# A change to a kernel

A Trainium2 kernel in raw Bass. Each change is traced through the code before it is run; then its result is given, and at the end why.

## The inputs

From the reference program:

~~~python
kernel_name = 'mk_vit_tower_d2_tok_img512_r4_5cd7cf'
~~~

The reference program's inputs, by name, type and shape:

~~~text
x: float32 [16, 1, 128, 128]
L0_tok_W1_w: float32 [128, 256]
L0_tok_W1_b: float32 [128]
L0_tok_W1_sw: float32 [128, 256]
L0_tok_W1_sb: float32 [128]
L0_tok_W2_w: float32 [128, 256]
L0_tok_W2_b: float32 [128]
L0_tok_W2_sw: float32 [128, 256]
L0_tok_W2_sb: float32 [128]
L0_tok_W3_w: float32 [128, 128]
L0_tok_W3_b: float32 [128]
L0_tok_eps_in1: float32 [256]
L0_tok_eps_out1: float32 [128]
L0_tok_eps_in2: float32 [256]
L0_tok_eps_out2: float32 [128]
L0_attn_qkv: float32 [128, 3, 8, 64]
L0_attn_q_bias: float32 [8, 64]
L0_attn_positional: float32 [64, 8, 64]
L0_attn_out_w: float32 [512, 128]
L0_attn_out_b: float32 [128]
L0_ffn_Wg: float32 [128, 8]
L0_ffn_bg: float32 [8]
L0_ffn_W1: float32 [8, 128, 512]
L0_ffn_b1: float32 [8, 512]
L0_ffn_W2: float32 [8, 512, 128]
L0_ffn_b2: float32 [8, 128]
L1_ffn_Wg: float32 [128, 8]
L1_ffn_W1: float32 [8, 128, 256]
L1_ffn_b1: float32 [8, 256]
L1_ffn_W2: float32 [8, 256, 128]
L1_ffn_b2: float32 [8, 128]
~~~

## The kernel

This version passes the check below. Parts that the changes do not touch are left out, as marked.

~~~python
import numpy as np
import concourse.bass as bass
from concourse import mybir
from contextlib import ExitStack
F32 = mybir.dt.float32
F32R = mybir.dt.float32r
BF16 = mybir.dt.bfloat16
ALU = mybir.AluOpType
ACT = mybir.ActivationFunctionType
AX = mybir.AxisListType
P = 128
B, L, X = 16, 64, 128
TOK = B * L
NT = TOK // P
HALF = TOK // 2
TH = NT // 2
KT = 2
HEADS, HD = 8, 64
NP = HEADS // 2
FREQS = 64
E0, F0 = 8, 512
FT = F0 // P
E1, F1 = 8, 256
CAP = L * 2 // E1
SLOT = 2 * CAP
EPS = 1e-5
E_CAP = float(np.exp(40.0))
MASKED = -1000.0 * HD ** 0.5
NREL = 4
NS = NREL + 2
EO, EI, EOC, BIAS = 0, 256, 260, 262
W3, B3, OB, QB, WO, BG, WG0, WG1 = 0, 128, 256, 384, 388, 900, 908, 916
SMALL = 924
IDENT, PE_, SINS, REV, SLOTS, CONSTS = 0, 128, 256, 320, 328, 360
RAW0 = F0 + FT * X
RAW1 = F1 + 2 * X + 2 + 1
def qkv_bank(n):
    return (0, 1, 2, 3, 5, 6)[n % 6] if n < 12 else (4, 5, 6, 7, 2, 3)[n % 6]
def tower(nc, x_cols, tok_w, tok_eps, qkv_w, pos_w, small, consts, moe0, moe0_b1, moe0_b2, moe1, rel_dram, comb_dram, out):
    names = ["dve_step", "in_tok_w0", "in_tok_w1", "in_eps", "in_x0", "in_x1", "in_small", "in_consts", "in_qkv", "in_pos", "in_moe1",
             "idle_made", "table", "pads_made", "pads_out", "block_zeros", "half_made", "zeros_made",
             "eps_abs", "eps_sqrt", "eps_sign", "eps_root", "noise_outer", "noisy_w", "noisy_b", "pe_bias", "out_bias",
             "gate_full", "inner_full", "gate", "gate_cap", "gate_exp", "gate_log", "gate_sum", "gate_sigmoid",
             "gated_inner", "mixed", "embed_full", "h_ready",
             "ln_stats", "ln_moments", "ln_eps", "ln_rstd", "ln_out",
             "turned", "xt_hi", "xt_lo", "qkv_w_hi", "qkv_w_lo",
             "qkv_full", "q_even", "q_odd", "k_ready", "v_ready", "v_ready_act", "emb_full", "emb_ready",
             "scores_full", "pos_ready", "qk_ready", "rel_added", "row_max", "shifted", "probs", "prob_sum",
             "prob_rsum", "normed", "probs_turned", "probs_t", "heads_full", "heads_t", "mixed_full", "h1_ready",
# ... lines 50 to 57 left out
    with ExitStack() as ctx:
        S = {n: ctx.enter_context(nc.semaphore(n)) for n in names}
        for n in range(NREL):
            for kind in ("rel_out", "rel_in"):
                S[kind, n] = ctx.enter_context(nc.semaphore(f"{kind}{n}"))
        for n in range(2):
            for kind in ("in_raw", "in_b1", "in_b2", "in_comb"):
                S[kind, n] = ctx.enter_context(nc.semaphore(f"{kind}{n}"))
        def sb(where, name, *shape, dt=F32):
            return where.enter_context(nc.sbuf_tensor(name, [P, *shape], dt))
        banks = ctx.enter_context(nc.psum_tensor("banks", [P, 8, 512], F32))
# ... lines 69 to 93 left out
        spare = sb(ctx, "spare", 4)
        s_prob = sb(ctx, "s_prob", NT, P)
        ident = cst[:, IDENT:IDENT + P]
        with ExitStack() as tok:
# ... lines 98 to 101 left out
            bn = sb(tok, "bn", 2)
            gate = sb(tok, "gate", 2, HALF)
            u = sb(tok, "u", 2, HALF)
            softplus = sb(tok, "softplus", 2, HALF)
            inner = sb(tok, "inner", 2, HALF)
            mixed = sb(tok, "mixed", 2, HALF)
        with ExitStack() as att:
            k_emb = sb(att, "k_emb", NP, B + 1, L)
            v_sb = sb(att, "v_sb", NT, HEADS * HD)
            score = sb(att, "score", NS, NP, 2, L)
            probs_t = sb(att, "probs_t", 2, NP, P)
            heads_t = sb(att, "heads_t", 2, NP, P)
            q_block = sb(att, "q_block", NP, B, 2, L)
            qw_hi = sb(att, "qw_hi", 3 * HEADS * HD, dt=F32R)
            qw_lo = sb(att, "qw_lo", 3 * HEADS * HD, dt=F32R)
            qw = sb(att, "qw", 3 * HEADS * HD)
            pw = sb(att, "pw", HEADS * HD)
            pos_sb = sb(att, "pos_sb", NREL, 2, L, NP)
            rel_sb = sb(att, "rel_sb", NREL, 2, L, NP)
            pads = sb(att, "pads", 2, L * NP)
            srow = sb(att, "srow", 3, NT, 8)
        u1_hi = sb(ctx, "u1_hi", E1, F1, dt=F32R)
# ... lines 124 to 153 left out
        def read_rel(sp, t):
            n, k = t % NREL, t // NREL
            sp.wait_ge(S["rel_out", n], 16 * (k + 1))
            if k:
                sp.wait_ge(S["rel_added"], t - NREL + 1)
            for n2 in range(2):
                sp.dma_start(rel_sb[n2 * L:(n2 + 1) * L, n].rearrange("p b c n -> p b (c n)"),
                             bass.AP(tensor=rel_dram.tensor, offset=n * P * 1024 + n2 * L * 1024 + (L - 1) * NP,
                                     ap=[[1024 - NP, L], [512, 2], [1, 256]])).then_inc(S["rel_in", n], 16)
        @block.sync
        def _(sp):
# ... lines 165 to 170 left out
            sp.dma_start(pw[0:FREQS], pos_w).then_inc(S["in_pos"], 16)
            sp.dma_start(qw[:], qkv_w).then_inc(S["in_qkv"], 16)
            sp.dma_start(sml[:], small).then_inc(S["in_small"], 16)
            for e in range(2):
# ... lines 175 to 183 left out
            def write_rel(t):
                n, k = t % NREL, t // NREL
                sp.wait_ge(S["pos_ready"], t + 1)
                if k:
                    sp.wait_ge(S["rel_in", n], 32 * k)
                sp.dma_start(bass.AP(tensor=rel_dram.tensor, offset=n * P * 1024, ap=[[1024, P], [512, 2], [1, 256]]),
                             pos_sb[:, n].rearrange("p b c n -> p b (c n)")).then_inc(S["rel_out", n], 16)
            for t in range(2):
                write_rel(t)
            for t in range(2):
                read_rel(sp, t)
            for t in range(2, NREL):
                write_rel(t)
                read_rel(sp, t)
            for t in range(NREL, NT):
                write_rel(t)
                if t > NREL:
                    read_rel(sp, t - 1)
            read_rel(sp, NT - 1)
            for e in (2, 3):
                sp.wait_ge(S["w_lo"], e - 1)
                sp.dma_start(raw[e % 2][:], moe0[e]).then_inc(S["in_raw", e % 2], 16)
            sp.wait_ge(S["combT"], 1)
            sp.dma_start(comb_dram, comb_t[0:NT * E0]).then_inc(S["comb_out"], 16)
            sp.wait_ge(S["comb_out"], 16)
            for e in range(E0):
                if e >= 2:
                    sp.wait_ge(S["silu"], 8 * (e - 1))
                    sp.dma_start(b1[e % 2][:], moe0_b1[e]).then_inc(S["in_b1", e % 2], 16)
                    if 4 <= e + 1 < E0:
                        sp.wait_ge(S["w_lo"], e)
                        sp.dma_start(raw[(e + 1) % 2][:], moe0[e + 1]).then_inc(S["in_raw", (e + 1) % 2], 16)
                    sp.wait_ge(S["y_scaled"], 2 + 2 * (e - 1))
                    sp.dma_start(b2s[e % 2][:], moe0_b2[e]).then_inc(S["in_b2", e % 2], 16)
                sp.dma_start(comb_bc[e % 2][:], bass.AP(tensor=comb_dram.tensor, offset=e * TOK, ap=[[0, P], [1, TOK]]))\
                    .then_inc(S["in_comb", e % 2], 16)
            out_v = out.rearrange("(t b) l x -> (b l) t x", b=2)
            for c in range(2):
                sp.wait_ge(S["h4_ready"], c + 1)
                sp.dma_start(out_v[:, c * TH:(c + 1) * TH], h_a[:, c * TH:(c + 1) * TH]).then_inc(S["out_done"], 16)
            sp.wait_ge(S["out_done"], 32)
        @block.gpsimd
        def _(pool):
            pool.memset(mhalf[:], -0.5).then_inc(S["half_made"], 1)
            def rstd_of(k, c):
                cols = slice(c * TH, (c + 1) * TH)
                n = 2 * k + c
                pool.wait_ge(S["ln_moments"], TH * (n + 1))
                pool.tensor_scalar(var_eps[:, k, cols], mv[:, k, cols, 1], EPS, None, ALU.add).then_inc(S["ln_eps"], 1)
                pool.wait_ge(S["ln_eps"], n + 1)
                pool.tensor_tensor(rstd[:, k, cols], var_eps[:, k, cols], mhalf[:, cols], ALU.pow).then_inc(S["ln_rstd"], 1)
            pool.wait_ge(S["half_made"], 1)
            for n2 in range(2):
                rows = slice(n2 * L, (n2 + 1) * L)
                if n2:
                    pool.wait_ge(S["block_zeros"], 1)
                pool.memset(q_block[rows, :, :, 1 - n2, :].rearrange("p n b i -> p (n b) i"), 0.0).then_inc(S["block_zeros"], 1)
            pool.wait_ge(S["block_zeros"], 2)
            pool.wait_ge(S["in_consts"], 16)
            pool.wait_ge(S["in_small"], 16)
            pool.tensor_tensor(pe_b3[:], cst[:, PE_:PE_ + X], sml[:, B3:B3 + X], ALU.add).then_inc(S["pe_bias"], 1)
            pool.wait_ge(S["qkv_w_hi"], 1)
            pool.tensor_tensor(qw_lo[:], qw[:], qw_hi[:].bitcast(F32), ALU.subtract).then_inc(S["qkv_w_lo"], 1)
            pool.memset(s_prob[:], 0.0).then_inc(S["zeros_made"], 1)
            for c in range(2):
                rstd_of(0, c)
            pool.wait_ge(S["h_ready"], 2)
            for t in range(NT):
                pool.tensor_tensor(h_b[:, t], h_a[:, t], sml[:, OB:OB + X], ALU.add).then_inc(S["out_bias"], 1)
            def low_weights(e, j):
                pool.wait_ge(S["w_hi"], e + 1)
                pool.tensor_tensor(w_lo[j][:], raw[j][:], w_hi[j][:].bitcast(F32), ALU.subtract)\
                    .then_inc(S["w_lo"], 1)
            for e in range(2):
                low_weights(e, e)
            for t in range(NT):
                a = score[:, t % NS].rearrange("p n b j -> p (n b) j")
                if t == 6:
                    rstd_of(1, 0)
                pool.wait_ge(S["prob_rsum"], t + 1)
                pool.tensor_tensor(a, a, srow[:, 2, t].unsqueeze(2).broadcast_to([P, 8, L]), ALU.mult)\
                    .then_inc(S["normed"], 1)
            rstd_of(1, 1)
            def accumulate(e, c):
                pool.wait_ge(S["y_scaled"], 2 + 2 * e + c + 1)
                pool.wait_ge(S["acc"], 2 + 2 * e + c)
                pool.tensor_tensor(acc[:, c], acc[:, c], scaled[:, c], ALU.add).then_inc(S["acc"], 1)
            pool.wait_ge(S["acc_start"], 2)
            pool.nop().then_inc(S["acc"], 2)
            with pool.Fori(0, 3) as i:
                for j in (1, 0):
                    low_weights(2 * i + (3 - j), 1 - j)
                    for c in range(2):
                        accumulate(2 * i + (1 - j), c)
            for c in range(2):
                accumulate(6, c)
            accumulate(7, 0)
            for c in range(2):
                rstd_of(2, c)
            pool.wait_ge(S["u1_hi"], 1)
            pool.tensor_tensor(u1_lo[:], m1[:, :, 0:F1], u1_hi[:].bitcast(F32), ALU.subtract).then_inc(S["u1_lo"], 1)
            for c in range(2):
                rstd_of(3, c)
            for c in range(2):
                tiles = slice(c * TH, (c + 1) * TH)
                pool.wait_ge(S["xn_hi"], c + 1)
                pool.tensor_tensor(xn_lo[:, tiles], xn[:, tiles], xn_hi[:, tiles].bitcast(F32), ALU.subtract)\
                    .then_inc(S["xn_lo"], 1)
            for g in range(4):
                pool.wait_ge(S["onehot"], g + 1)
                pool.tensor_tensor(gated[:, 2 * g:2 * g + 2].rearrange("p t e s -> p (t e) s"),
                                   onehot[:, 2 * g:2 * g + 2].rearrange("p t e s -> p (t e) s").bitcast(F32),
                                   choice[:, 2, 2 * g:2 * g + 2].rearrange("p t e -> p (t e)").unsqueeze(2)
                                   .broadcast_to([P, 2 * E1, SLOT]), ALU.mult).then_inc(S["gated"], 1)
        @block.scalar
        def _(act):
            act.wait_ge(S["eps_abs"], 1)
            act.activation(eps_f[:, 2], eps_f[:, 0], ACT.Sqrt).then_inc(S["eps_sqrt"], 1)
            act.wait_ge(S["in_eps"], 16)
            act.activation(eps_f[:, 1], eps[:, 0:BIAS], ACT.Sign).then_inc(S["eps_sign"], 1)
            act.wait_ge(S["half_made"], 1)
            act.activation(spare[:, 3:4], mhalf[:, 0:1], ACT.Exp).then_inc(S["table"], 1)
            act.wait_ge(S["noisy_b"], 1)
            for c in range(2):
                act.wait_ge(S["gate_full"], c + 1)
                act.activation(u[:, c], bank[2 * c][:], ACT.Exp, bias=bn[:, 0:1]).then_inc(S["gate_exp"], 1)
            for c in range(2):
                act.wait_ge(S["gate_cap"], c + 1)
                act.activation(softplus[:, c], u[:, c], ACT.Ln, bias=1.0, scale=0.5).then_inc(S["gate_log"], 1)
            for c in range(2):
                act.wait_ge(S["gate_sum"], c + 1)
                act.activation(u[:, c], softplus[:, c], ACT.Sigmoid).then_inc(S["gate_sigmoid"], 1)
            act.wait_ge(S["in_qkv"], 16)
            act.activation(qw_hi[:], qw[:], ACT.Copy).then_inc(S["qkv_w_hi"], 1)
            def turned_hi(n, b, cols):
                act.wait_ge(S["turned"], n + 1)
                act.activation(xt_hi[:, cols], bank[b][:], ACT.Copy).then_inc(S["xt_hi"], 1)
            def copy_qk(c):
                for np_ in range(NP):
                    n = 12 * c + np_
                    act.wait_ge(S["qkv_full"], n + 1)
                    act.activation(q_block[0:L, np_, c * 8:(c + 1) * 8, 0, :],
                                   bank[qkv_bank(n)][0:L].rearrange("p (b i) -> p b i", b=8), ACT.Identity,
                                   bias=sml[0:L, QB + np_:QB + np_ + 1]).then_inc(S["q_even"], 1)
                if c:
                    copy_scores(2)
                for np_ in range(NP):
                    n = 12 * c + NP + np_
                    act.wait_ge(S["qkv_full"], n + 1)
                    act.activation(k_emb[:, np_, c * 8:(c + 1) * 8].rearrange("p b i -> p (b i)"), bank[qkv_bank(n)][:], ACT.Copy)\
                        .then_inc(S["k_ready"], 1)
            def copy_scores(t):
                both = banks[:, 2 * (t % 2):2 * (t % 2) + 2].rearrange("p h (m s j) -> p (h m) s j", m=4, s=2)
                act.wait_ge(S["scores_full"], t + 1)
                if t >= NREL:
                    act.wait_ge(S["rel_out", t % NREL], 16 * (t // NREL))
                act.activation(pos_sb[:, t % NREL].rearrange("p b c n -> p n b c"),
                               both[:, :, 1].rearrange("p (n b) c -> p n b c", n=NP), ACT.Copy).then_inc(S["pos_ready"], 1)
                if t >= NS:
                    act.wait_ge(S["probs_turned"], t - NS + 1)
                act.activation(score[:, t % NS].rearrange("p n b j -> p (n b) j"), both[:, :, 0], ACT.Copy)\
                    .then_inc(S["qk_ready"], 1)
            def exps(t):
                act.wait_ge(S["shifted"], t + 1)
                a = score[:, t % NS].rearrange("p n b j -> p (n b j)")
                act.activation(a, a, ACT.Exp, scale=HD ** -0.5).then_inc(S["probs"], 1)
            for c in range(2):
                act.wait_ge(S["ln_stats"], (c + 1) * TH)
                act.activation(h_a[:, c * TH:(c + 1) * TH].rearrange("p t x -> p (t x)"), bank[5 + c][:], ACT.Copy)\
                    .then_inc(S["h_ready"], 1)
            turned_hi(0, 7, slice(0, HALF))
            copy_qk(0)
            act.wait_ge(S["in_small"], 16)
            act.activation(wg_hi[:], sml[:, WG0:WG0 + E0], ACT.Copy).then_inc(S["gate_w_hi"], 1)
            for e in range(2):
                act.wait_ge(S["in_raw", e], 16)
                act.activation(w_hi[e][:], raw[e][:], ACT.Copy).then_inc(S["w_hi"], 1)
            turned_hi(1, 4, slice(HALF, TOK))
            for t in range(2):
                copy_scores(t)
            copy_qk(1)
            exps(0)
            copy_scores(3)
            for t in range(2):
                act.wait_ge(S["qkv_full"], 12 + 2 * NP + t + 1)
                act.activation(v_sb[:, TH + t], bank[qkv_bank(12 + 2 * NP + t)][:], ACT.Copy).then_inc(S["v_ready_act"], 1)
            for t in range(NT + 1):
                if t >= 1:
                    act.wait_ge(S["probs_turned"], t)
                    if t >= 3:
                        act.wait_ge(S["heads_full"], t - 2)
                    act.activation(probs_t[:, (t - 1) % 2].rearrange("p n j -> p (n j)"), bank[4][:], ACT.Copy)\
                        .then_inc(S["probs_t"], 1)
                if t == NT - 1:
# ... lines 378 to 384 left out
                if t >= 1:
# ... lines 386 to 388 left out
                    for b2 in range(2):
                        act.activation(heads_t[:, (t - 1) % 2, :, b2 * L:(b2 + 1) * L],
                                       bank[5 + b2][:, 0:NP * L].rearrange("p (n i) -> p n i", n=NP), ACT.Copy)\
                            .then_inc(S["heads_t"], 1)
            def silus(e, c, j, first=False):
                if c == 0:
                    act.wait_ge(S["in_b1", j], 8 * (e - j) + 16)
                for ft in range(FT):
                    n = 8 * e + 4 * c + ft
                    act.wait_ge(S["p1_full"], n + 1)
                    if not first:
                        act.wait_ge(S["h_lo"], n - 3)
                    act.activation(hid[:, ft], bank[ft][:], ACT.Silu, bias=b1[j][:, ft:ft + 1]).then_inc(S["silu"], 1)
            def high_weights(e, j):
                act.wait_ge(S["in_raw", j], 8 * (e - j) + 16)
                act.wait_ge(S["y_full"], 2 * e)
                act.activation(w_hi[j][:], raw[j][:], ACT.Copy).then_inc(S["w_hi"], 1)
            act.wait_ge(S["mixed_full"], NT)
            silus(0, 0, 0, first=True)
            turned_hi(3, 7, slice(HALF, TOK))
            for c in range(2):
                act.wait_ge(S["h1_turned"], c + 1)
                act.activation(acc[:, c], bank[5 + c][:], ACT.Copy).then_inc(S["acc_start"], 1)
            silus(0, 1, 0)
            act.wait_ge(S["router"], 1)
            act.activation(rt[:, 9, 0:NT], rt[:, 8, 0:NT], ACT.Tanh, scale=0.5).then_inc(S["router"], 1)
            act.wait_ge(S["combT_full"], 1)
            act.activation(comb_t[0:NT * E0], bank[5][0:NT * E0, 0:P], ACT.Copy).then_inc(S["combT"], 1)
            silus(1, 0, 1)
            with act.Fori(0, 3) as i:
# ... lines 419 to 424 left out
            act.wait_ge(S["in_moe1"], 16)
            act.activation(u1_hi[:], m1[:, :, 0:F1], ACT.Copy).then_inc(S["u1_hi"], 1)
            def copy_turned(n, b, c):
                act.wait_ge(S["turned"], n + 1)
                act.activation(x4t[:, c * TH:(c + 1) * TH].rearrange("p t j -> p (t j)"), bank[b][:], ACT.Copy)\
                    .then_inc(S["x4t"], 1)
            for c in range(2):
                act.wait_ge(S["ln_stats"], 2 * NT + (c + 1) * TH)
                act.activation(h_a[:, c * TH:(c + 1) * TH].rearrange("p t x -> p (t x)"), bank[4 + c][:], ACT.Copy)\
                    .then_inc(S["h2_ready"], 1)
            for c in range(2):
                copy_turned(4 + c, 6 + c, c)
            act.wait_ge(S["zeros_made"], 1)
            for c in range(2):
                tiles = slice(c * TH, (c + 1) * TH)
                act.wait_ge(S["self_shift"], c + 1)
                for b2 in range(2):
                    rows = slice(b2 * L, (b2 + 1) * L)
                    act.activation(s_prob[rows, tiles, b2 * L:(b2 + 1) * L], s_shift[rows, tiles], ACT.Exp)\
                        .then_inc(S["self_probs"], 1)
            for c in range(2):
                act.wait_ge(S["self_turned"], c + 1)
                act.activation(s_pt[:, c * TH:(c + 1) * TH].rearrange("p t j -> p (t j)"), bank[2 + c][:], ACT.Copy)\
                    .then_inc(S["self_pt"], 1)
            for c in range(2):
                copy_turned(6 + c, c, c)
            def high_tokens(c):
                tiles = slice(c * TH, (c + 1) * TH)
                act.wait_ge(S["ln_out"], 3 * NT + (c + 1) * TH)
                act.activation(xn_hi[:, tiles], xn[:, tiles], ACT.Copy).then_inc(S["xn_hi"], 1)
            high_tokens(0)
            act.wait_ge(S["choice"], 1)
            act.activation(choice[:, 1], choice[:, 0], ACT.Exp).then_inc(S["choice"], 1)
            high_tokens(1)
            act.wait_ge(S["choice_turned"], 1)
            act.activation(st[0:NT * E1, 0], bank[3][0:NT * E1, 0:P], ACT.Copy).then_inc(S["choice_t"], 1)
            act.activation(spare[:, 1:2], mhalf[:, 0:1], ACT.Gelu).then_inc(S["table"], 1)
            for g in range(4):
                act.wait_ge(S["gather_full"], g + 1)
                act.activation(xg_hi[:, :, 2 * g:2 * g + 2].rearrange("p e t s -> p t e s"),
                               bank[4 + g][:].rearrange("p (t e s) -> p t e s", t=2, e=E1), ACT.Copy)\
                    .then_inc(S["xg_hi"], 1)
            def copy_y(eg):
                act.wait_ge(S["y_turned"], 2 * eg + 1)
                act.activation(y_nat[:, 0:TH, eg], bank[6][:].rearrange("p (t x) -> p t x", t=TH), ACT.Copy)\
                    .then_inc(S["y_ready0"], 1)
            for e in range(E1):
                act.wait_ge(S["e1_full"], e + 1)
                if e >= 2:
                    act.wait_ge(S["e1_y_full"], e - 1)
                for ft in range(2):
                    act.activation(hmid[:, e % 2, ft], bank[e % 2][:, ft * NT * SLOT:(ft + 1) * NT * SLOT], ACT.Gelu,
                                   bias=m1[:, e, RAW1 - 3 + ft:RAW1 - 2 + ft]).then_inc(S["gelu"], 1)
                if e == 5:
                    copy_y(0)
            copy_y(1)
        @block.tensor
        def _(pe):
            mm = pe.matmul
            def three(out_, l_hi, l_lo, r_hi, r_lo, start=True, stop=True):
                mm(out_, l_hi, r_hi, start=start, stop=False)
                mm(out_, l_hi, r_lo, start=False, stop=False)
                return mm(out_, l_lo, r_hi, start=False, stop=stop)
            def turn(k, c, b, src):
                for t in range(TH):
                    pe.wait_ge(S["ln_out"], (2 * k + c) * TH + t + 1)
                    last = pe.transpose(bank[b][:, t * P:(t + 1) * P], src[:, c * TH + t], ident)
                last.then_inc(S["turned"], 1)
            def keep_busy(n, b):
                for _ in range(n):
                    mm(bank[b][:], idle[:, 0:P], idle[:], start=True, stop=True)
            pe.wait_ge(S["idle_made"], 1)
            keep_busy(10, 7)
            for layer, full in ((0, "gate_full"), (1, "inner_full")):
                pe.wait_ge(S["noisy_w"], layer + 1)
                for c in range(2):
                    pe.wait_ge(S["in_x0"] if c == 0 else S["in_x1"], 16)
                    for kt in range(KT):
                        last = mm(bank[2 * c + layer][:], wn[:, layer, kt], x_in[:, c, kt], start=kt == 0, stop=kt == KT - 1)
                    last.then_inc(S[full], 1)
            pe.wait_ge(S["in_pos"], 16)
            pe.wait_ge(S["in_consts"], 16)
            for np_ in range(NP):
                last = mm(bank[4][:, np_ * L:(np_ + 1) * L], pw[0:FREQS, np_ * P:(np_ + 1) * P],
                          cst[0:FREQS, SINS:SINS + L], start=True, stop=True)
            last.then_inc(S["emb_full"], 1)
            keep_busy(10, 7)
            pe.wait_ge(S["pe_bias"], 1)
            for c in range(2):
                for t in range(TH):
                    mm(bank[5 + c][:, t * P:(t + 1) * P], ident, pe_b3[:], start=t == 0, stop=False)
            pe.wait_ge(S["in_small"], 16)
            for c in range(2):
                pe.wait_ge(S["mixed"], c + 1)
                for t in range(TH):
                    last = mm(bank[5 + c][:, t * P:(t + 1) * P], mixed[:, c, t * P:(t + 1) * P], sml[:, W3:W3 + X],
                              start=False, stop=t == TH - 1)
                last.then_inc(S["embed_full"], 1)
            def project(c):
                cols = slice(c * HALF, (c + 1) * HALF)
                pe.wait_ge(S["qkv_w_lo"], 1)
                pe.wait_ge(S["xt_lo"], c + 1)
                for m in range(12):
                    n = 12 * c + m
                    qkv_bank_free(n)
                    if m < 8:
                        w = slice(m * P, (m + 1) * P)
                        last = three(bank[qkv_bank(n)][:], qw_hi[:, w], qw_lo[:, w], xt_hi[:, cols], xt_lo[:, cols])
                    else:
                        x_ = slice(c * HALF + (m - 8) * P, c * HALF + (m - 7) * P)
                        w = slice(8 * P, 12 * P)
                        last = three(bank[qkv_bank(n)][:], xt_hi[:, x_], xt_lo[:, x_], qw_hi[:, w], qw_lo[:, w])
                    last.then_inc(S["qkv_full"], 1)
                    if c and m in (3, 7):
                        scores(2 + m // 7)
            def qkv_bank_free(n):
                if n < 12:
                    if n in (4, 5):
                        pe.wait_ge(S["h_ready"], n - 3)
                    if n >= 6:
                        wait_item(n - 6)
                else:
                    m = n - 12
                    if m in (0, 3):
                        pe.wait_ge(S["xt_lo"], 2 if m == 0 else 1)
                    elif m in (4, 5):
                        pe.wait_ge(S["pos_ready"], 2)
                        pe.wait_ge(S["qk_ready"], 2)
                    elif m in (10, 11):
                        pe.wait_ge(S["pos_ready"], 4)
                        pe.wait_ge(S["qk_ready"], 4)
                    else:
                        wait_item({1: 10, 2: 11}[m] if m < 6 else n - 6)
            def wait_item(n):
                c, m = n // 12, n % 12
                if m < 4:
                    pe.wait_ge(S["q_even"], 4 * c + m + 1)
                    pe.wait_ge(S["q_odd"], 4 * c + m + 1)
                elif m < 8:
                    pe.wait_ge(S["k_ready"], 4 * c + m - 3)
                elif c and m < 10:
                    pe.wait_ge(S["v_ready_act"], m - 7)
                else:
                    pe.wait_ge(S["v_ready"], 4 * c + m - 7 - 2 * c)
            def scores(t):
# ... lines 570 to 573 left out
                if t == 0:
                    pe.wait_ge(S["emb_ready"], 1)
                    pe.wait_ge(S["block_zeros"], 2)
                for item in {0: (6, 7), 1: (8, 9), 3: (16, 17), 5: (22, 23)}.get(t, ()):
                    wait_item(item)
                if t >= 2:
                    pe.wait_ge(S["pos_ready"], t - 1)
                    pe.wait_ge(S["qk_ready"], t - 1)
                for np_ in range(NP):
                    for b2 in range(2):
                        img = 2 * t + b2
                        o = (np_ % 2 * 2 + b2) * P
                        last = mm(bank[2 * (t % 2) + np_ // 2][:, o:o + P], q_block[:, np_, img].rearrange("p n i -> p (n i)"),
                                  k_emb[:, np_, img::B - img], start=True, stop=True)
                last.then_inc(S["scores_full"], 1)
            keep_busy(10, 7)
            turn(0, 0, 7, xn)
            keep_busy(6, 0)
            project(0)
            pe.wait_ge(S["emb_ready"], 1)
            turn(0, 1, 4, xn)
            scores(0)
# ... lines 596 to 610 left out
            for t in range(NT + 2):
# ... lines 612 to 614 left out
                if 1 <= t <= NT:
# ... lines 616 to 618 left out
                    else:
                        pe.wait_ge(S["probs_t"], t - 1)
                    for np_ in range(NP):
                        last = pe.transpose(bank[4][:, np_ * P:(np_ + 1) * P],
                                            score[:, (t - 1) % NS, np_].rearrange("p b j -> p (b j)"), ident)
# ... lines 624 to 626 left out
                if 2 <= t:
# ... lines 628 to 630 left out
                    else:
                        pe.wait_ge(S["h1_ready"], t - 2)
                    for np_ in range(NP):
                        last = mm(bank[7][:, 0:X], heads_t[:, (t - 2) % 2, np_], sml[:, WO + np_ * X:WO + (np_ + 1) * X],
                                  start=np_ == 0, stop=np_ == NP - 1)
                    last.then_inc(S["mixed_full"], 1)
                if t == NT:
                    pe.wait_ge(S["qk_ready"], NT)
                    turn(1, 0, 2, xn)
                if 1 <= t <= NT:
# ... lines 641 to 649 left out
                    for b2 in range(2):
                        keys = slice(b2 * L, (b2 + 1) * L)
                        for np_ in range(NP):
                            for n2 in range(2):
                                h = 2 * np_ + n2
# ... lines 655 to 658 left out
            def down(e, c, j, first=False):
                if first:
                    pe.wait_ge(S["acc_start"], 2)
                pe.wait_ge(S["y_scaled"], 2 * e + c + 1)
                for ft in range(FT):
                    pe.wait_ge(S["h_lo"], 8 * e + 4 * c + ft + 1)
                    w = slice(F0 + ft * X, F0 + (ft + 1) * X)
                    last = three(bank[6 + c][:], w_hi[j][:, w], w_lo[j][:, w], hid_hi[:, c, ft], hid_lo[:, c, ft],
                                 start=ft == 0, stop=ft == FT - 1)
                last.then_inc(S["y_full"], 1)
            pe.nop().then_inc(S["y_full"], 2)
            up(0, 0, 0, first=True, parts=(1, 2, 3))
            def turn_h1(c):
                pe.wait_ge(S["h1_ready"], (c + 1) * TH)
                pe.wait_ge(S["heads_t"], 2 * NT)
                for t in range(TH):
                    last = pe.transpose(bank[5 + c][:, t * P:(t + 1) * P], h_b[:, c * TH + t], ident)
                last.then_inc(S["h1_turned"], 1)
            pe.wait_ge(S["gate_w_lo"], 1)
            for t in range(NT):
                if t == TH:
# ... lines 680 to 683 left out
                    pe.wait_ge(S["silu"], 1)
                    keep_busy(5, 0)
                    pe.wait_ge(S["xt_lo"], 4)
                w = slice(t * P, (t + 1) * P)
# ... lines 688 to 706 left out
            def tile_of(src, t):
                return src[:, t // TH, t % TH * P:(t % TH + 1) * P]
# ... lines 709 to 720 left out
            def self_scores(c):
                pe.wait_ge(S["x4t"], c + 1)
                for t in range(c * TH, (c + 1) * TH):
                    for b2 in range(2):
                        img = slice((2 * t + b2) * L, (2 * t + b2 + 1) * L)
                        o = t % TH * L
                        last = mm(bank[c][b2 * L:(b2 + 1) * L, o:o + L], x4f[:, img], x4f[:, img], start=True, stop=True)
                last.then_inc(S["self_full"], 1)
            keep_busy(7, 0)
            turn(2, 0, 6, xn)
            keep_busy(2, 0)
            turn(2, 1, 7, xn)
            keep_busy(2, 0)
            self_scores(0)
            self_scores(1)
            keep_busy(3, 6)
            for c in range(2):
                pe.wait_ge(S["self_probs"], 2 * c + 2)
                for t in range(TH):
                    last = pe.transpose(bank[2 + c][:, t * P:(t + 1) * P], s_prob[:, c * TH + t], ident)
                last.then_inc(S["self_turned"], 1)
            for c in range(2):
# ... lines 743 to 747 left out
            def choose(c):
                pe.wait_ge(S["x4t"], 2 + c + 1)
                for t in range(c * TH, (c + 1) * TH):
                    last = mm(bank[2][:, t * E1:(t + 1) * E1], x4t[:, t], sml[:, WG1:WG1 + E1], start=True, stop=True)
                return last
            keep_busy(20, 6)
            turn(3, 0, 0, xn)
            turn(3, 1, 1, xn)
            choose(0)
            choose(1).then_inc(S["choice_full"], 1)
            keep_busy(7, 6)
            pe.wait_ge(S["choice"], 3)
            pe.transpose(bank[3][0:NT * E1, 0:P], choice[:, 2].rearrange("p t e -> p (t e)"), ident)\
                .then_inc(S["choice_turned"], 1)
            keep_busy(11, 6)
            pe.wait_ge(S["top"], 1)
            pe.transpose(bank[2][:, 0:NT * E1], st[0:NT * E1, 5], ident[0:NT * E1, 0:NT * E1]).then_inc(S["slots_turned"], 1)
            keep_busy(4, 7)
            for t in range(NT):
                pe.wait_ge(S["onehot"], 1 + t // 2)
# ... lines 768 to 773 left out
            def turn_gates(g):
                pe.wait_ge(S["gated"], g + 1)
                pe.wait_ge(S["onehot"], 4)
                if g >= 2:
                    pe.wait_ge(S["c_ready"], g - 1)
                for k in range(4):
                    t, eg = 2 * g + k // 2, k % 2
                    last = pe.transpose(bank[2 + g % 2][:, k * P:(k + 1) * P],
                                        gated[:, t, eg * 4:(eg + 1) * 4].rearrange("p e s -> p (e s)"), ident)
                last.then_inc(S["c_turned"], 1)
            def up1(e):
                if e >= 2:
                    pe.wait_ge(S["gelu"], 2 * e - 2)
                for ft in range(2):
                    w = slice(ft * P, (ft + 1) * P)
                    last = three(bank[e % 2][:, ft * NT * SLOT:(ft + 1) * NT * SLOT], u1_hi[:, e, w], u1_lo[:, e, w],
                                 xg_hi[:, e].rearrange("p t s -> p (t s)"), xg_lo[:, e].rearrange("p t s -> p (t s)"))
                last.then_inc(S["e1_full"], 1)
            def down1(e):
                pe.wait_ge(S["gelu"], 2 * e + 2)
                if e >= 2:
                    pe.wait_ge(S["e1_y"], e - 1)
                for ft in range(2):
                    last = mm(bank[4 + e % 2][:, 0:NT * SLOT], m1[:, e, F1 + ft * X:F1 + (ft + 1) * X],
                              hmid[:, e % 2, ft], start=ft == 0, stop=ft == 1)
                last.then_inc(S["e1_y_full"], 1)
            def turn_y(eg):
                pe.wait_ge(S["e1_y"], 4 * (eg + 1))
                for c in range(2):
                    if eg:
                        pe.wait_ge(S["y_ready0"] if c == 0 else S["y_ready1"], 1)
                    for t in range(TH):
                        last = pe.transpose(bank[6 + c][:, t * P:(t + 1) * P],
                                            y_g[:, c * TH + t, eg * 4:(eg + 1) * 4].rearrange("p e s -> p (e s)"), ident)
                    last.then_inc(S["y_turned"], 1)
            def combine(eg, c):
                pe.wait_ge(S["y_ready0"] if c == 0 else S["y_ready1"], eg + 1)
                pe.wait_ge(S["c_ready"], 4)
                for t in range(TH):
                    tt = c * TH + t
                    last = mm(bank[2 + c][:, t * P:(t + 1) * P], c_mat[:, tt, eg], y_nat[:, tt, eg],
                              start=eg == 0 and t == 0, stop=eg == 1 and t == TH - 1)
                return last
            turn_gates(0)
            turn_gates(1)
            pe.wait_ge(S["u1_lo"], 1)
            pe.wait_ge(S["xg_lo"], 4)
            up1(0)
            for e in range(E1):
                if e + 1 < E1:
                    up1(e + 1)
                if e < 2:
                    turn_gates(2 + e)
                down1(e)
                if e == 4:
                    turn_y(0)
                if e in (5, 6):
                    combine(0, e - 5)
            keep_busy(2, 0)
            turn_y(1)
            for c in range(2):
                combine(1, c).then_inc(S["h4_full"], 1)
        @block.vector
        def _(dve):
            steps = [0]
            def link(ins):
                steps[0] += 1
                ins.then_inc(S["dve_step"], 1)
                dve.wait_ge(S["dve_step"], steps[0])
            dve.memset(idle[:], 0.0).then_inc(S["idle_made"], 1)
            dve.memset(pads[:], MASKED).then_inc(S["pads_made"], 1)
            dve.wait_ge(S["in_eps"], 16)
            dve.scalar_tensor_tensor(out=eps_f[:, 0], in0=eps[:, 0:BIAS], scalar=-1.0, in1=eps[:, 0:BIAS], op0=ALU.mult, op1=ALU.max)\
               .then_inc(S["eps_abs"], 1)
            dve.wait_ge(S["eps_sign"], 1)
            dve.wait_ge(S["eps_sqrt"], 1)
            dve.tensor_tensor(eps_f[:, 0], eps_f[:, 1], eps_f[:, 2], ALU.mult).then_inc(S["eps_root"], 1)
            dve.wait_ge(S["eps_root"], 1)
            for layer in range(2):
                dve.wait_ge(S["in_tok_w0"] if layer == 0 else S["in_tok_w1"], 16)
                for kt in range(KT):
                    ei = EI + 2 * layer + kt
                    dve.scalar_tensor_tensor(out=outer[:, layer, kt], in0=tw[:, 2 * layer + 1, kt],
                                             scalar=eps_f[:, 0, ei:ei + 1], in1=eps_f[:, 0, layer * P:(layer + 1) * P],
                                             op0=ALU.mult, op1=ALU.mult).then_inc(S["noise_outer"], 1)
                b = BIAS + 2 * layer
                dve.scalar_tensor_tensor(out=bn[:, layer:layer + 1], in0=eps[:, b + 1:b + 2],
                                         scalar=eps_f[:, 0, EOC + layer:EOC + layer + 1], in1=eps[:, b:b + 1],
                                         op0=ALU.mult, op1=ALU.add).then_inc(S["noisy_b"], 1)
                dve.wait_ge(S["noise_outer"], 2 * layer + 2)
                dve.tensor_tensor(wn[:, layer], tw[:, 2 * layer], outer[:, layer], ALU.add).then_inc(S["noisy_w"], 1)
            for c in range(2):
                dve.wait_ge(S["gate_exp"], c + 1)
                dve.tensor_scalar(u[:, c], u[:, c], E_CAP, None, ALU.min).then_inc(S["gate_cap"], 1)
                dve.wait_ge(S["noisy_b"], 1)
                dve.wait_ge(S["gate_full"], c + 1)
                dve.tensor_scalar(gate[:, c], bank[2 * c][:], bn[:, 0:1], None, ALU.add).then_inc(S["gate"], 1)
            dve.wait_ge(S["noisy_b"], 2)
            for c in range(2):
                dve.wait_ge(S["gate"], c + 1)
                dve.wait_ge(S["inner_full"], c + 1)
                dve.scalar_tensor_tensor(out=inner[:, c], in0=bank[2 * c + 1][:], scalar=bn[:, 1:2], in1=gate[:, c],
                                         op0=ALU.add, op1=ALU.mult).then_inc(S["gated_inner"], 1)
            for c in range(2):
                dve.wait_ge(S["gate_log"], c + 1)
                dve.tensor_tensor(softplus[:, c], softplus[:, c], gate[:, c], ALU.add).then_inc(S["gate_sum"], 1)
            dve.wait_ge(S["noisy_w"], 2)
            dve.wait_ge(S["gate_sum"], 2)
            dve.wait_ge(S["emb_full"], 1)
            dve.tensor_copy(k_emb[:, :, B], bank[4][:, 0:NP * L].rearrange("p (n v) -> p n v", n=NP)).then_inc(S["emb_ready"], 1)
            for c in range(2):
                dve.wait_ge(S["gate_sigmoid"], c + 1)
                dve.wait_ge(S["gated_inner"], c + 1)
                dve.tensor_tensor(mixed[:, c], inner[:, c], u[:, c], ALU.mult).then_inc(S["mixed"], 1)
            def norm_stats(k, src, t):
                dve.bn_stats(stats[:, k, t], src[:, t]).then_inc(S["ln_stats"], 1)
            def norm_moment(k, t):
                dve.wait_ge(S["ln_stats"], k * NT + t + 1)
                dve.bn_aggr(mv[:, k, t], stats[:, k, t]).then_inc(S["ln_moments"], 1)
            def norm_moments(k, c):
                for t in range(c * TH, (c + 1) * TH):
                    norm_moment(k, t)
            def norm_apply(k, c, src):
                dve.wait_ge(S["ln_rstd"], 2 * k + c + 1)
                for t in range(c * TH, (c + 1) * TH):
                    dve.tensor_scalar(xn[:, t], src[:, t], mv[:, k, t, 0:1], rstd[:, k, t:t + 1], ALU.subtract, ALU.mult)\
                        .then_inc(S["ln_out"], 1)
            def turned_lo(n, b, cols):
                dve.wait_ge(S["xt_hi"], n + 1)
                dve.tensor_tensor(xt_lo[:, cols], bank[b][:], xt_hi[:, cols].bitcast(F32), ALU.subtract)\
                    .then_inc(S["xt_lo"], 1)
            for c in range(2):
                dve.wait_ge(S["embed_full"], c + 1)
                for t in range(TH):
                    dve.bn_stats(stats[:, 0, c * TH + t], bank[5 + c][:, t * X:(t + 1) * X]).then_inc(S["ln_stats"], 1)
                norm_moments(0, c)
            for c in range(2):
                dve.wait_ge(S["h_ready"], c + 1)
                norm_apply(0, c, h_a)
            def probs_of(t):
                return score[:, t % NS].rearrange("p n b j -> p (n b) j")
            def add_rel(t):
                dve.wait_ge(S["qk_ready"], t + 1)
                dve.wait_ge(S["rel_in", t % NREL], 32 * (t // NREL + 1))
                dve.tensor_tensor(score[:, t % NS], score[:, t % NS], rel_sb[:, t % NREL].rearrange("p b j n -> p n b j"),
                                  ALU.add).then_inc(S["rel_added"], 1)
            def row_max(t):
                dve.wait_ge(S["rel_added"], t + 1)
                dve.reduce_max(srow[:, 0, t], probs_of(t), AX.X).then_inc(S["row_max"], 1)
            def shift(t):
                dve.wait_ge(S["row_max"], t + 1)
                dve.tensor_tensor(probs_of(t), probs_of(t), srow[:, 0, t].unsqueeze(2).broadcast_to([P, 8, L]), ALU.subtract)\
                    .then_inc(S["shifted"], 1)
            def row_sum(t):
                dve.wait_ge(S["probs"], t + 1)
                dve.reduce_sum(srow[:, 1, t], probs_of(t), AX.X).then_inc(S["prob_sum"], 1)
            def row_recip(t):
                dve.wait_ge(S["prob_sum"], t + 1)
                dve.reciprocal(srow[:, 2, t], srow[:, 1, t]).then_inc(S["prob_rsum"], 1)
            def q_odd(c):
                for np_ in range(NP):
                    n = 12 * c + np_
                    dve.wait_ge(S["qkv_full"], n + 1)
                    dve.tensor_scalar(q_block[L:P, np_, c * 8:(c + 1) * 8, 1, :],
                                      bank[qkv_bank(n)][L:P].rearrange("p (b i) -> p b i", b=8),
                                      sml[L:P, QB + np_:QB + np_ + 1], None, ALU.add).then_inc(S["q_odd"], 1)
            def copy_v(c):
                for t in range(2 * c, TH):
                    n = 12 * c + 2 * NP + t
                    dve.wait_ge(S["qkv_full"], n + 1)
                    dve.tensor_copy(v_sb[:, c * TH + t], bank[qkv_bank(n)][:]).then_inc(S["v_ready"], 1)
# ... lines 945 to 981 left out
            def splits(e, c, steps=range(FT + 1)):
                dve.wait_ge(S["y_full"], 2 * e + c + 1)
                for ft in steps:
                    n = 8 * e + 4 * c + ft
                    if ft < FT:
                        dve.wait_ge(S["silu"], n + 1)
                        dve.tensor_copy(hid_hi[:, c, ft], hid[:, ft]).then_inc(S["h_hi"], 1)
                    if ft:
                        dve.wait_ge(S["h_hi"], n)
                        dve.tensor_tensor(hid_lo[:, c, ft - 1], hid[:, ft - 1], hid_hi[:, c, ft - 1].bitcast(F32),
                                          ALU.subtract).then_inc(S["h_lo"], 1)
# ... lines 993 to 998 left out
            def bc(v):
                return v.unsqueeze(2).broadcast_to([P, NT, E0])
# ... lines 1001 to 1020 left out
            def scale(e, c, j):
                dve.wait_ge(S["y_full"], 2 + 2 * e + c + 1)
                if c == 0:
                    dve.wait_ge(S["in_comb", j], 8 * (e - j) + 16)
                    dve.wait_ge(S["in_b2", j], 8 * (e - j) + 16)
                dve.wait_ge(S["acc"], 2 * e + c + 1)
                dve.scalar_tensor_tensor(out=scaled[:, c], in0=bank[6 + c][:], scalar=b2s[j][:],
                                         in1=comb_bc[j][:, c * HALF:(c + 1) * HALF], op0=ALU.add, op1=ALU.mult)\
                    .then_inc(S["y_scaled"], 1)
# ... lines 1030 to 1051 left out
            def self_front(c):
                tiles = slice(c * TH, (c + 1) * TH)
                sc = bank[c][:, 0:TH * L].rearrange("p (t j) -> p t j", t=TH)
                dve.wait_ge(S["self_full"], c + 1)
                link(dve.reduce_max(s_row[:, 0, tiles], sc, AX.X))
                dve.tensor_tensor(s_shift[:, tiles], sc, s_row[:, 0, tiles].unsqueeze(2).broadcast_to([P, TH, L]), ALU.subtract)\
                    .then_inc(S["self_shift"], 1)
            def self_sum(c):
                tiles = slice(c * TH, (c + 1) * TH)
                dve.wait_ge(S["self_probs"], 2 * c + 2)
                link(dve.reduce_sum(s_row[:, 1, tiles], s_prob[:, tiles], AX.X))
                dve.reciprocal(s_row[:, 2, tiles], s_row[:, 1, tiles]).then_inc(S["self_rsum"], 1)
            self_front(0)
# ... lines 1065 to 1089 left out
            R = slice(0, NT * E1)
# ... lines 1091 to 1116 left out
            def low_gathered(g):
                dve.wait_ge(S["xg_hi"], g + 1)
                dve.tensor_tensor(xg_lo[:, :, 2 * g:2 * g + 2].rearrange("p e t s -> p t e s"),
                                  bank[4 + g][:].rearrange("p (t e s) -> p t e s", t=2, e=E1),
                                  xg_hi[:, :, 2 * g:2 * g + 2].rearrange("p e t s -> p t e s").bitcast(F32), ALU.subtract)\
                    .then_inc(S["xg_lo"], 1)
            def copy_gates(g):
                dve.wait_ge(S["c_turned"], g + 1)
                dve.tensor_copy(c_mat[:, 2 * g:2 * g + 2].rearrange("p t g x -> p (t g x)"), bank[2 + g % 2][:])\
                    .then_inc(S["c_ready"], 1)
            def copy_y(eg):
                dve.wait_ge(S["y_turned"], 2 * eg + 2)
                dve.tensor_copy(y_nat[:, TH:NT, eg], bank[7][:].rearrange("p (t x) -> p t x", t=TH)).then_inc(S["y_ready1"], 1)
# ... lines 1130 to 1160 left out
def kernel(**inputs):
# ... lines 1162 to 1164 left out
    def rows(v):
        return np.broadcast_to(v[None, :], (P, v.shape[0]))
    def parts(w):
        return w.reshape(-1, P, w.shape[-1]).transpose(1, 0, 2).reshape(P, -1)
# ... lines 1169 to 1175 left out
    small = np.concatenate(
        [tok["W3_w"].T, rows(tok["W3_b"]), rows(a["L0_attn_out_b"]), a["L0_attn_q_bias"].reshape(NP, P).T,
         parts(a["L0_attn_out_w"]), rows(a["L0_ffn_bg"]), a["L0_ffn_Wg"], a["L1_ffn_Wg"]], 1)
    moe = []
# ... lines 1180 to 1190 left out
    for name, v in arrays.items():
        arrays[name] = np.ascontiguousarray(v)
        args.append(nc.dram_tensor(name, v.shape, F32, kind="ExternalInput").ap())
    args.append(nc.dram_tensor("rel_dram", (NREL, P, 1024), F32, kind="Internal").ap())
    args.append(nc.dram_tensor("comb_dram", (NT * E0, P), F32, kind="Internal").ap())
    out = nc.dram_tensor("out", (B, L, X), F32, kind="ExternalOutput").ap()
# ... lines 1197 to 1200 left out
~~~

## The check

Each version is built for the chip and then run in the instruction-level simulator with its race detector on. The run must end, and the outputs must be finite and agree with the reference within bounds. A version can fail by a data race, a semaphore race, a deadlock, NaN or inf, wrong values, a read of memory that it has not written, or a refusal by the build. The simulator fills memory that was never written with NaN and refuses most reads of bytes that still belong to an earlier tile. The race detector takes semaphore waits and drains, with what follows from them, as order. Queue order serves between TensorE's matmuls and transposes, except in the row-tile case below; on another engine it does not order a compute instruction's write after an earlier compute instruction's read, whatever the distance. It also counts as data races, when nothing orders them, two engines on one PSUM bank and 32-partition quadrant, reads included; two matmuls from different row tiles of one tiling mode into one bank and quadrant; and two Pool instructions in which different Q7 cores both read or both write the same 16 partitions, the cores being counted from each operand's start partition. A wait on an engine's compute instruction covers its earlier compute instructions. Most reads of SBUF or PSUM bytes last written under another tensor's name are refused, padding included.

## Change 1, to the kernel above

~~~diff
--- before.py
+++ after.py
@@ -244,9 +244,9 @@
             pool.tensor_tensor(pe_b3[:], cst[:, PE_:PE_ + X], sml[:, B3:B3 + X], ALU.add).then_inc(S["pe_bias"], 1)
             pool.wait_ge(S["qkv_w_hi"], 1)
             pool.tensor_tensor(qw_lo[:], qw[:], qw_hi[:].bitcast(F32), ALU.subtract).then_inc(S["qkv_w_lo"], 1)
+            for c in range(2):
+                rstd_of(0, c)
             pool.memset(s_prob[:], 0.0).then_inc(S["zeros_made"], 1)
-            for c in range(2):
-                rstd_of(0, c)
             pool.wait_ge(S["h_ready"], 2)
             for t in range(NT):
                 pool.tensor_tensor(h_b[:, t], h_a[:, t], sml[:, OB:OB + X], ALU.add).then_inc(S["out_bias"], 1)
@@ -313,8 +313,6 @@
             for c in range(2):
                 act.wait_ge(S["gate_sum"], c + 1)
                 act.activation(u[:, c], softplus[:, c], ACT.Sigmoid).then_inc(S["gate_sigmoid"], 1)
-            act.wait_ge(S["in_qkv"], 16)
-            act.activation(qw_hi[:], qw[:], ACT.Copy).then_inc(S["qkv_w_hi"], 1)
             def turned_hi(n, b, cols):
                 act.wait_ge(S["turned"], n + 1)
                 act.activation(xt_hi[:, cols], bank[b][:], ACT.Copy).then_inc(S["xt_hi"], 1)
@@ -508,7 +506,7 @@
                 last = mm(bank[4][:, np_ * L:(np_ + 1) * L], pw[0:FREQS, np_ * P:(np_ + 1) * P],
                           cst[0:FREQS, SINS:SINS + L], start=True, stop=True)
             last.then_inc(S["emb_full"], 1)
-            keep_busy(10, 7)
+            keep_busy(3, 7)
             pe.wait_ge(S["pe_bias"], 1)
             for c in range(2):
                 for t in range(TH):
@@ -868,23 +866,27 @@
                 dve.wait_ge(S["noisy_b"], 1)
                 dve.wait_ge(S["gate_full"], c + 1)
                 dve.tensor_scalar(gate[:, c], bank[2 * c][:], bn[:, 0:1], None, ALU.add).then_inc(S["gate"], 1)
-            dve.wait_ge(S["noisy_b"], 2)
-            for c in range(2):
+            def gated_inner(c):
                 dve.wait_ge(S["gate"], c + 1)
                 dve.wait_ge(S["inner_full"], c + 1)
                 dve.scalar_tensor_tensor(out=inner[:, c], in0=bank[2 * c + 1][:], scalar=bn[:, 1:2], in1=gate[:, c],
                                          op0=ALU.add, op1=ALU.mult).then_inc(S["gated_inner"], 1)
+            dve.wait_ge(S["noisy_b"], 2)
+            gated_inner(0)
             for c in range(2):
                 dve.wait_ge(S["gate_log"], c + 1)
+                dve.wait_ge(S["gate"], c + 1)
                 dve.tensor_tensor(softplus[:, c], softplus[:, c], gate[:, c], ALU.add).then_inc(S["gate_sum"], 1)
-            dve.wait_ge(S["noisy_w"], 2)
+            gated_inner(1)
+            dve.wait_ge(S["in_qkv"], 16)
+            dve.tensor_copy(qw_hi[:], qw[:]).then_inc(S["qkv_w_hi"], 1)
+            for c in range(2):
+                dve.wait_ge(S["gate_sigmoid"], c + 1)
+                dve.wait_ge(S["gated_inner"], c + 1)
+                dve.tensor_tensor(mixed[:, c], inner[:, c], u[:, c], ALU.mult).then_inc(S["mixed"], 1)
             dve.wait_ge(S["gate_sum"], 2)
             dve.wait_ge(S["emb_full"], 1)
             dve.tensor_copy(k_emb[:, :, B], bank[4][:, 0:NP * L].rearrange("p (n v) -> p n v", n=NP)).then_inc(S["emb_ready"], 1)
-            for c in range(2):
-                dve.wait_ge(S["gate_sigmoid"], c + 1)
-                dve.wait_ge(S["gated_inner"], c + 1)
-                dve.tensor_tensor(mixed[:, c], inner[:, c], u[:, c], ALU.mult).then_inc(S["mixed"], 1)
             def norm_stats(k, src, t):
                 dve.bn_stats(stats[:, k, t], src[:, t]).then_inc(S["ln_stats"], 1)
             def norm_moment(k, t):
~~~

### Trace

1. Hunks in order.
   - Pool: `rstd_of(0, c)` moves ahead of the `s_prob` memset (`var_eps`, `rstd`, `ln_moments`, `ln_eps`, `ln_rstd`, `zeros_made`).
   - ACT: loses its `in_qkv` wait and the `qw_hi` copy that raised `qkv_w_hi`.
   - PE: `keep_busy(10, 7)` becomes `keep_busy(3, 7)` (bank 7).
   - DVE: `gated_inner` becomes a function, with call 1 placed after the softplus adds. A `gate` wait is added to the adds, and `noisy_w` ≥ 2 is dropped. `qw_hi` is now copied here. The `mixed` products come before the `k_emb[:, :, B]` copy (bank 4, `emb_ready`).

2. Pool move. `rstd_of(0, 0)` waits for `ln_moments` ≥ 4, and `rstd_of(0, 1)` for ≥ 8. Each then waits for its own `ln_eps` (1, 2), and `half_made` was waited earlier. `s_prob` is allocated in `ctx` before the token stack, so it shares no bytes with it. Its first other writer is ACT, behind `act.wait_ge(S["zeros_made"], 1)`. Does Pool stall something needed for `ln_moments`? The chain is DVE stats, then `embed_full`, then `mixed`, and nothing in it needs the memset. `pe_bias` and `qkv_w_lo` are both issued earlier.

3. `qw_hi` producer. DVE waits `in_qkv` ≥ 16, copies, and increments `qkv_w_hi`. It is the only increment of that semaphore in the printed code. Pool waits for 1 and raises `qkv_w_lo`, and PE waits for that in `project`. RAW into PE therefore follows through Pool. The operands are SBUF F32 to F32R, the same kind of copy as `dve.tensor_copy(hid_hi[:, c, ft], hid[:, ft])`, and both sides are full-partition, 1536 elements, without overlap.

4. Could `qw_hi` land on live token bytes? In floats, the attention stack runs `k_emb` 0–4352, `v_sb` to 8448, `score` to 11520, `probs_t` to 12544, `heads_t` to 13568, `q_block` to 21760, then `qw_hi`. Part of the token allocation is left out. The index uses give about `tw` 1024, `x_in` 2048, `wn` and `outer` 512 each, `eps` 266, `eps_f` 786, `bn` 2, and five arrays of 1024: roughly 10270 at most. `qw_hi` lies clear of it.

5. Deadlock through `in_qkv`? The SP issues `pw` and then `qw` with no wait between. The old code needed `in_pos` (through `emb_full`) before `mixed`, so `qw` is issued without needing `mixed`. Pool waits for DVE here, yet DVE's products depend on ACT, PE and DMA and, of Pool's work, only on the earlier `half_made`, and Pool's `pe_bias` also precedes Pool's wait. No cycle forms.

6. Gate chain. `noisy_b` ≥ 2 precedes `gated_inner(0)`, so `bn[:, 1:2]` is ready. For c = 0 the add waits `gate_log` 1 and `gate` 1; for c = 1, 2 and 2. The added `gate` wait replaces the one that formerly came from the earlier inner loop. `gated_inner(1)` waits `gate` 2 and `inner_full` 2, and reads bank 3. ACT's sigmoid writes `u[:, c]` after `gate_sum`, itself behind `gate_log`, so the Ln read is done.

7. Products. For c = 0 the waits are `gate_sigmoid` 1 and `gated_inner` 1; for c = 1, 2 and 2. PE reads `mixed` after `mixed` c + 1. Banks 1 and 3 are rewritten only in `project(0)`, after PE has waited `mixed` 2, which follows `gated_inner` 2. Bank 0 is rewritten by `keep_busy(6, 0)` after `ln_out`, later still.

8. `k_emb[:, :, B]` without the `noisy_w` wait. The slots are floats 1024–1088, 2112–2176, 3200–3264 and 4288–4352, over token bytes. Are readers of `tw`, `outer`, `wn` or `x_in` still open? `emb_full` is raised by PE after it waited `noisy_w` 2 and issued both layers' matmuls, and a wait on an engine's compute instruction covers its earlier compute instructions. So `dve.wait_ge(S["emb_full"], 1)` carries the dropped order.

   Might a slot touch `u`, `inner` or `mixed`? The older order wrote `k_emb` before the products consumed them, which would have spoiled values. `softplus` lies past `k_emb`, and `gate` reads have been waited through `gate_sum` 2 and `gated_inner` 2.

9. Bank 4. The embedding matmuls write it before `emb_full`, and DVE reads it. PE's next write is `turn(0, 1, 4, xn)`, after `pe.wait_ge(S["emb_ready"], 1)`. `project(0)` uses banks 0, 1, 2, 3, 5 and 6 only. The delayed copy thus collides with nothing; `scores(0)` also waits for `emb_ready`, though that function is partly left out.

10. `keep_busy(3, 7)` only shortens dummy matmuls into bank 7, whose next PE use is in queue order. Its count feeds no semaphore.

11. Removed ACT waits. ACT reads `qw` nowhere else. Its `q_block` writes follow `qkv_full`, which follows `qkv_w_lo`, issued after Pool's `block_zeros` ≥ 2. Later reuse of the `qw` bytes behind `qkv_full` also follows DVE's read, through `qkv_w_hi`.

12. Weighing: no fault was found. The riskiest access is the `k_emb[:, :, B]` write over reused token bytes without `noisy_w`, closed by the `emb_full` wait. The left-out allocation lines leave a small doubt. A pass is forecast.

Verdict before the run: it passes the check (chance of passing: 92 in 100).

### Result

The version passed the check.

## Why change 1 passed

A near version failed with a data race:

~~~text
RaceCondition: Single-core race (core 0)
READ(gate) without proper synchronization with prior op WRITE(gate) which is DVE instruction #16, but this READ is only synchronized with DVE instructions through #15.
Prior Instruction I-2111 : DVE TensorScalarPtr wait:S[gate_full]>=2 out=[dt.float32@gate_set+512:[[1024, 128], [1, 512]]] in=[dt.float32@banks_set+1024:[[4096, 128], [1, 512]], dt.float32@bn_set:[[2, 128], [1, 1]]] op0=AluOpType.add reverse0=False op1=AluOpType.bypass reverse1=False apply_transpose=False is_tensor_scalar_addr=False is_scalar_tensor_tensor=False is_tensor_tensor_scan=False negate_second_output=False  update:S[gate]++1
[cut]
~~~

From that version to this one:

~~~diff
--- before.py
+++ after.py
@@ -876,4 +876,5 @@
             for c in range(2):
                 dve.wait_ge(S["gate_log"], c + 1)
+                dve.wait_ge(S["gate"], c + 1)
                 dve.tensor_tensor(softplus[:, c], softplus[:, c], gate[:, c], ALU.add).then_inc(S["gate_sum"], 1)
             gated_inner(1)
~~~

The likeliest break was the second softplus add. Before, both inner products ran ahead of the adds, so `dve.wait_ge(S["gate"], c + 1)` for c = 1 already ordered every later DVE read of `gate[:, 1]`. The change moves `gated_inner(1)` behind the adds, and only `gated_inner(0)`, with its wait for `gate` ≥ 1, stays in front.

The near version therefore reached the add for c = 1 with only `gate_log` ≥ 2. That wait leads back through ACT's Ln to the second `gate_cap`, which is DVE instruction 15 by count. The write of `gate[:, 1]` is the next one. The message says exactly this: the write is "DVE instruction #16", the read is synchronized "through #15". I-2111 waits `S[gate_full]>=2` and writes at `gate_set+512`, so it is the c = 1 write. The printed part does not show the reading instruction, but among the printed lines only the add for c = 1 fits: `gated_inner(1)`, the other reader of `gate[:, 1]`, waits for `gate` ≥ 2 itself.

The added `dve.wait_ge(S["gate"], c + 1)` closes it. The Trainium skill's VectorE page states the rule: the pipeline flush does not make a same-engine read-after-write safe, and a semaphore does.

On a chip. No chip run of this version is shown, and a pass in the simulator leaves that open.

The trace in hindsight. The forecast was right. Step 6 decided it: the added `gate` wait replaces the one lost with the earlier inner loop.

Step 7 is false where it says "Banks 1 and 3 are rewritten only in `project(0)`". `project(1)` and `scores(t)` for odd t also write bank 3, and `scores(t)` for even t and `self_scores(1)` write bank 1. Those come later, so the finding stands. Its "later still" for bank 0 holds only against the `mixed` wait, since `keep_busy(6, 0)` runs before `project(0)`.

Step 4's token sizes and placement rest on left-out allocation lines. Step 9's remark on `scores(0)` is borne out by the printed `emb_ready` wait under `if t == 0:`, although other lines of that function are left out. The pass leaves no race there in the simulator.

To carry over. When a DVE instruction whose wait covered a later DVE read is moved behind that read, check that a wait or an explicit drain ahead of the read still covers its producer. A wait that reaches only the instruction before the producer does not order it.
